# A change to a kernel

A Trainium2 kernel in raw Bass. Each change is traced through the code before it is run; then its result is given, and at the end why.

## The inputs

From the reference program:

~~~python
kernel_name = 'mk_decoder_preln_d2_seqx_r4_218c71'
~~~

The reference program's inputs, by name, type and shape:

~~~text
x: float32 [16, 256, 256]
ctx_1024: float32 [16, 256, 256]
fside_Bx1xSxS2_0: float32 [16, 1, 256, 256]
L0_attn_Wq: float32 [16, 256, 64]
L0_attn_Wk: float32 [16, 256, 64]
L0_attn_Wv: float32 [16, 256, 64]
L0_attn_Wo: float32 [16, 64, 256]
L0_attn_bq: float32 [16, 64]
L0_attn_bk: float32 [16, 64]
L0_attn_bv: float32 [16, 64]
L0_attn_bo: float32 [256]
L0_xattn_Wq: float32 [1024, 256]
L0_xattn_Wk: float32 [1024, 256]
L0_xattn_Wv: float32 [1024, 256]
L0_xattn_Wo: float32 [256, 1024]
L0_ffn_norm_weight: float32 [256]
L0_ffn_gate_w: float32 [8, 256]
L0_ffn_w1: float32 [8, 512, 256]
L0_ffn_b1: float32 [8, 512]
L0_ffn_w2: float32 [8, 256, 512]
L0_ffn_b2: float32 [8, 256]
L1_attn_w_qkv: float32 [768, 256]
L1_attn_w_out: float32 [256, 256]
L1_xattn_Wq: float32 [256, 256]
L1_xattn_bq: float32 [256]
L1_xattn_Wk: float32 [256, 256]
L1_xattn_bk: float32 [256]
L1_xattn_Wv: float32 [256, 256]
L1_xattn_bv: float32 [256]
L1_ffn_w_q: float32 [256, 512]
L1_ffn_w_k: float32 [256, 512]
L1_ffn_w_gate: float32 [256, 64]
L1_ffn_value_experts: float32 [8, 8, 256, 64]
L1_ffn_output_experts: float32 [8, 8, 64, 256]
~~~

## The kernel

This version passes the check below. Parts that the changes do not touch are left out, as marked.

~~~python
from contextlib import ExitStack
import concourse.bass as bass
from concourse import mybir
ALU = mybir.AluOpType
ACT = mybir.ActivationFunctionType
F32 = mybir.dt.float32
X = mybir.AxisListType.X
P = 128
D = 256
DC = D // P
S = 256
ST = S // P
# ... lines 13 to 17 left out
def late(g, n):
    return not isinstance(g, int) or g >= n
# ... lines 20 to 33 left out
def lagged(b, s, d, steps):
    back = s - d
    at = back % steps
    over = (at - back) // steps
    if isinstance(b, int):
        n = b * steps + back
        if n < 0 or n >= B * steps:
            return None
        return n, at, b - over
    return b * steps + back, at, (b - over if over else b)
def constants(nc, c):
    with nc.semaphore("s_zero") as filled, nc.semaphore("s_const") as const_ready, \
# ... lines 46 to 48 left out
        def _(pool):
            nc.gpsimd.memset(c.ident[:], 0.0).then_inc(filled, 1)
            nc.gpsimd.memset(c.causal[:], 0.0).then_inc(filled, 1)
            nc.gpsimd.memset(c.causal_min[:], 0.0).then_inc(filled, 1)
            nc.gpsimd.memset(c.keep[:], 1.0).then_inc(filled, 1)
# ... lines 54 to 89 left out
def batch_stats(nc, dve, c, stats, b):
# ... lines 91 to 94 left out
        last = nc.vector.bn_stats(c.bn[:, i, :], c.x[:, bass.ds(b * ST + i, 1), :].rearrange("p a d -> p (a d)"))
# ... lines 96 to 99 left out
        last = nc.vector.bn_aggr(c.mv2[:, i, :], c.bn[:, i, :])
    last.then_inc(stats, 1)
    dve.wait_ge(stats, 3 * b + 2)
    nc.vector.tensor_scalar(c.mv[:, bass.ds(b * ST, ST), :].rearrange("p a d -> p (a d)"),
                            c.mv2[:].rearrange("p a d -> p (a d)"), 1.0, None, ALU.mult).then_inc(stats, 1)
def attention(nc, c, tag, w_pairs, wo, load_next, cross=False, causal=False, bias=None, bo=None):
    PAIRS = 8
    LAST = 4
    with ExitStack() as ctx:
        sb = lambda name, shape: ctx.enter_context(nc.sbuf_tensor(f"{tag}_{name}", shape, F32))
        ps = lambda name: ctx.enter_context(nc.psum_tensor(f"{tag}_{name}", [P, 512], F32))
# ... lines 111 to 114 left out
        xn = sb("xn", [P, ST, D])
        xnT = sb("xnT", [P, DC, S])
        if cross:
# ... lines 118 to 125 left out
        pr = sb("pr", [P, 4, ST, S])
        prT = sb("prT", [P, 4, ST, S])
        zT = sb("zT", [P, 2, S])
        mx = sb("mx", [P, 2, ST])
        nmx = sb("nmx", [P, 2, ST])
        sums = sb("sums", [P, 4, ST])
        inv = sb("inv", [P, 4, ST])
        ps_q, ps_kv, ps_z, ps_out = ps("ps_q"), ps("ps_kv"), ps("ps_z"), ps("ps_out")
        ps_s = [ps("ps_s0"), ps("ps_s1")]
        ps_t = [ps("ps_t0"), ps("ps_t1")]
# ... lines 136 to 150 left out
        exped = sem("exped")
# ... lines 152 to 159 left out
        biased = sem("biased")
        stats = sem("stats")
        block = ctx.enter_context(nc.Block())
        def steps(eng, slot):
# ... lines 164 to 171 stand in the diff
                        sp.wait_ge(mask_ready, b)
# ... lines 173 to 178 stand in the diff
            @block.gpsimd
            def _(pool):
                def batch(b):
                    pool.wait_ge(ctx_in, 16 * b + 16)
                    if late(b, 1):
                        pool.wait_ge(proj, 2 * PAIRS * b)
# ... lines 185 to 190 left out
        def _(pe):
            c.wait_weights(pe, tag)
            def turn_x(b):
                pe.wait_ge(xn_ready, b + 1)
                if late(b, 1):
                    pe.wait_ge(q_ready, PAIRS * b)
                for dc in range(DC):
                    for i in range(ST):
                        last = nc.tensor.transpose(ps_q[:, dc * S + i * P:dc * S + (i + 1) * P],
                                                   xn[:, i, dc * P:(dc + 1) * P], c.ident[:])
                last.then_inc(xnT_ps, 1)
            def project(g, s, b):
# ... lines 203 to 210 left out
                if s == 0 and cross:
                    pe.wait_ge(ctx_ready, b + 1)
                src = ctxT if cross else xnT
# ... lines 214 to 223 left out
            def scores(g, s):
                pe.wait_ge(q_ready, g + 1)
                pe.wait_ge(k_ready, g + 1)
                for j in range(2):
                    if late(g, 1):
                        pe.wait_ge(maxed, 2 * g + j - 1)
                    for i in range(ST):
                        n = (i + 1) * P if causal else S
                        last = nc.tensor.matmul(ps_s[j][:, i * S:i * S + n], qT[:, s % 2, j, i * P:(i + 1) * P],
                                                kT[:, s % 2, 0:n], start=True, stop=True)
                    last.then_inc(scored, 1)
            def turn(g, s):
                for j in range(2):
# ... lines 237 to 239 left out
                    for i in range(ST):
                        for t in range(i + 1 if causal else ST):
                            last = nc.tensor.transpose(ps_t[j][:, t * S + i * P:t * S + (i + 1) * P],
# ... lines 243 to 283 left out
        def _(dve):
# ... lines 285 to 287 left out
            def normalise(b):
                if late(b, 1):
                    dve.wait_ge(xnT_ps, b)
                for i in range(ST):
                    n = b * ST + i
                    last = nc.vector.tensor_scalar(xn[:, i, :], c.x[:, bass.ds(n, 1), :].rearrange("p a d -> p (a d)"),
                                                   c.mv[:, bass.ds(n, 1), 0:1].rearrange("p a d -> p (a d)"),
                                                   rstd[:, bass.ds(n, 1)], ALU.subtract, ALU.mult)
# ... lines 296 to 300 left out
            def take_q(g, s):
# ... lines 302 to 304 left out
                for j in range(2):
                    if bias is not None:
                        last = nc.vector.tensor_scalar(qT[:, s % 2, j, :], ps_q[:, 0:S], bias["q"][:, s:s + 1],
                                                       c.half[:, j:j + 1], ALU.add, ALU.mult)
                    else:
                        last = nc.vector.tensor_scalar(qT[:, s % 2, j, :], ps_q[:, 0:S], c.half1[:, j:j + 1],
                                                       None, ALU.mult)
                last.then_inc(q_ready, 1)
            def row_max(g, s, j):
                dve.wait_ge(scored, 2 * g + j + 1)
                if late(g, 1):
                    dve.wait_ge(exped, 2 * g + j - 1)
                dve.sem_inc(c.waited, 1)
                for i in range(ST):
                    n = (i + 1) * P if causal else S
                    add = c.causal[:, (ST - 1 - i) * P:(ST - 1 - i) * P + n] if causal else mask[:, i, :]
                    last = nc.vector.tensor_tensor_reduce(sm[:, j, i, 0:n], ps_s[j][:, i * S:i * S + n], add, 1.0,
                                                          -3.0e38, ALU.add, ALU.max, mx[:, j, i:i + 1])
                last.then_inc(maxed, 1)
                dve.wait_ge(maxed, 2 * g + j + 1)
                nc.vector.tensor_scalar(nmx[:, j, :], mx[:, j, :], -1.0, None, ALU.mult).then_inc(negated, 1)
            def norm(g, s, j):
                r = 2 * (s % 2) + j
                dve.wait_ge(exped, 2 * g + j + 1)
                nc.vector.reciprocal(inv[:, r, :], sums[:, r, :]).then_inc(inverted, 1)
                dve.wait_ge(inverted, 2 * g + j + 1)
                for i in range(ST):
                    n = (i + 1) * P if causal else S
                    last = nc.vector.tensor_scalar(pr[:, r, i, 0:n], pr[:, r, i, 0:n], inv[:, r, i:i + 1], None, ALU.mult)
                last.then_inc(normed, 1)
            def take_z(g, s):
# ... lines 336 to 338 left out
                z = ps_z[:, (s % 2) * S:(s % 2 + 1) * S]
                if bias is not None:
                    nc.vector.tensor_scalar(zT[:, s % 2, :], z, bias["v"][:, s:s + 1], None, ALU.add).then_inc(zT_ready, 1)
                else:
                    nc.vector.tensor_copy(zT[:, s % 2, :], z).then_inc(zT_ready, 1)
            def add_to_x(b):
                dve.wait_ge(projected, PAIRS * b + PAIRS)
                xb = c.x[:, bass.ds(b * ST, ST), :].rearrange("p a d -> p (a d)")
                nc.vector.tensor_tensor(xb, xb, ps_out[:], ALU.add).then_inc(out_read, 1)
                dve.wait_ge(out_read, b + 1)
                if bo is not None:
                    for i in range(ST):
                        xt = c.x[:, bass.ds(b * ST + i, 1), :].rearrange("p a d -> p (a d)")
                        last = nc.vector.tensor_tensor(xt, xt, bo[:], ALU.add)
                    last.then_inc(biased, 1)
# ... lines 354 to 367 stand in the diff
                if at := lagged(b, s, 3, PAIRS):
                    take_z(at[0], at[1])
                if s == 2 and (not isinstance(b, int) or b + 1 < B):
                    normalise(b + 1)
                if (at := lagged(b, s, 4, PAIRS)) and at[1] == PAIRS - 1:
# ... lines 373 to 376 left out
        def _(act):
            nc.scalar.activation(rstd[:], c.mv[:, :, 1:2].rearrange("p a d -> p (a d)"), ACT.Sqrt,
                                 bias=c.eps[:]).then_inc(rstd_s, 1)
            c.wait_small(act, tag)
            def take_xT(b):
                act.wait_ge(xnT_ps, b + 1)
                nc.scalar.copy(xnT[:].rearrange("p c s -> p (c s)"), ps_q[:]).then_inc(xnT_ready, 1)
            def take_kv(g, s):
# ... lines 385 to 387 left out
                if bias is not None:
                    nc.scalar.activation(kT[:, s % 2, :], ps_kv[:, 0:S], ACT.Identity,
                                         bias=bias["k"][:, s:s + 1]).then_inc(k_ready, 1)
                else:
                    nc.scalar.copy(kT[:, s % 2, :], ps_kv[:, 0:S]).then_inc(k_ready, 1)
                if late(g, 4):
                    act.wait_ge(z_done, g - 3)
                nc.scalar.copy(v[:, s % 4, :, :].rearrange("p i m -> p (i m)"), ps_kv[:, S:2 * S]).then_inc(v_ready, 1)
            def exponentials(g, s, j):
# ... lines 397 to 400 left out
                for i in range(ST):
                    n = (i + 1) * P if causal else S
                    last = nc.scalar.activation(pr[:, r, i, 0:n], sm[:, j, i, 0:n], ACT.Exp, bias=nmx[:, j, i:i + 1],
                                                accum_out=sums[:, r, i:i + 1])
                last.then_inc(exped, 1)
            def take_prT(g, s, j):
# ... lines 407 to 410 left out
                if causal:
                    nc.scalar.copy(prT[:, r, 0, :], ps_t[j][:, 0:S])
                    nc.scalar.copy(prT[:, r, 1, P:S], ps_t[j][:, S + P:2 * S]).then_inc(prT_ready, 1)
                else:
                    nc.scalar.copy(prT[:, r, :, :].rearrange("p t s -> p (t s)"), ps_t[j][:]).then_inc(prT_ready, 1)
            def slot(b, s):
                if at := lagged(b, s, 0, PAIRS):
                    take_kv(at[0], at[1])
                if at := lagged(b, s, 1, PAIRS):
                    exponentials(at[0], at[1], 0)
                if at := lagged(b, s, 2, PAIRS):
                    take_prT(at[0], at[1], 0)
                if at := lagged(b, s, 1, PAIRS):
                    exponentials(at[0], at[1], 1)
                if s == PAIRS - 1 and (not isinstance(b, int) or b + 1 < B):
                    take_xT(b + 1)
                if at := lagged(b, s, 2, PAIRS):
# ... lines 428 to 430 left out
def experts(nc, c, tag, w1, w2, gate_w, b1, b2, norm_w, load_next):
    E, FC, LAST = 8, 4, 1
    with ExitStack() as ctx:
        sb = lambda name, shape: ctx.enter_context(nc.sbuf_tensor(f"{tag}_{name}", shape, F32))
        ps = lambda name: ctx.enter_context(nc.psum_tensor(f"{tag}_{name}", [P, 512], F32))
# ... lines 436 to 556 left out
        def _(dve):
# ... lines 558 to 560 left out
            nc.vector.tensor_tensor(ms[:], rstd[:], rstd[:], ALU.mult).then_inc(root, 1)
            dve.wait_ge(root, 6)
            nc.vector.tensor_tensor(ms[:], ms[:], c.mv[:, :, 1:2].rearrange("p a d -> p (a d)"), ALU.mult).then_inc(root, 1)
# ... lines 564 to 566 left out
            nc.vector.tensor_tensor(ms[:], ms[:], rstd[:], ALU.mult).then_inc(root, 1)
# ... lines 568 to 577 left out
            def add_y(b):
# ... lines 579 to 587 left out
                xb = c.x[:, bass.ds(b * ST, ST), :].rearrange("p a d -> p (a d)")
                nc.vector.tensor_tensor(xb, xb, y[:].rearrange("p a d -> p (a d)"), ALU.add).then_inc(summed, 1)
            def choose(b):
# ... lines 591 to 600 left out
                for r in range(2):
# ... lines 602 to 606 left out
                    if r == 0:
                        done(nc.vector.scalar_tensor_tensor(logits[:], one[:, 0], NEG_MIN, logits[:], ALU.mult, ALU.add))
                done(nc.vector.tensor_tensor(diff[:], top[:, 1, :], top[:, 0, :], ALU.subtract))
                dve.wait_ge(ex_ready, b + 1)
                nc.vector.tensor_scalar(wt[:, 0, :], ex[:], 1.0, None, ALU.add).then_inc(weighed, 1)
# ... lines 612 to 614 left out
                nc.vector.tensor_tensor(wt[:, 1, :], wt[:, 0, :], ex[:], ALU.mult).then_inc(weighed, 1)
                dve.wait_ge(weighed, 5 * b + 3)
                for r in range(2):
                    last = nc.vector.tensor_tensor(part[:, r], one[:, r], wt[:, r, :].unsqueeze(2).broadcast_to([P, ST, E]), ALU.mult)
                    last.then_inc(weighed, 1)
                dve.wait_ge(weighed, 5 * b + 5)
                done(nc.vector.tensor_tensor(mix[:, :, 0:E], part[:, 0], part[:, 1], ALU.add))
                assert k == PICKS
            def take_mixT(b):
# ... lines 624 to 629 left out
                xb = c.x[:, bass.ds(b * ST, ST), :].rearrange("p a d -> p (a d)")
                nc.vector.tensor_tensor(xb, xb, ps_m[:], ALU.add).then_inc(summed, 1)
            def add_expert(g, s, b):
                for i in range(ST):
# ... lines 634 to 636 left out
                    nc.vector.scalar_tensor_tensor(xt, ps_o[i][:, 0:D], mix[:, i, s:s + 1], xt, ALU.mult, ALU.add).then_inc(summed, 1)
# ... lines 638 to 654 left out
        def _(act):
            act.wait_ge(root, 3)
            nc.scalar.activation(rstd[:], c.mv[:, :, 1:2].rearrange("p a d -> p (a d)"), ACT.Sqrt, bias=c.eps[:]).then_inc(root, 1)
            act.wait_ge(root, 7)
            nc.scalar.activation(ms[:], ms[:], ACT.Sqrt, bias=rms_eps[:]).then_inc(root, 1)
# ... lines 660 to 665 left out
            def gelu(g, s):
                for f in range(FC):
                    act.wait_ge(h_ps, FC * g + f + 1)
                    if late(g, 2) and f == 0:
                        act.wait_ge(o_ps, 2 * g - 2)
# ... lines 671 to 683 stand in the diff
            run_steps(act, E, slot, LAST)
def small_heads(nc, c, tag, w_qk, w_v, load_next, softmax, bq=None, bk=None, bv=None, w_out=None):
    STEPS, J, HD, W = 4, 4, 16, 32
    V_LAG = 3 if softmax else 2
    B_LAG = V_LAG + 1
    LAST = B_LAG if softmax else B_LAG + 2
    SW = ST * S if softmax else 3 * P
    with ExitStack() as ctx:
        sb = lambda name, shape: ctx.enter_context(nc.sbuf_tensor(f"{tag}_{name}", shape, F32))
        ps = lambda name: ctx.enter_context(nc.psum_tensor(f"{tag}_{name}", [P, 512], F32))
        sem = lambda name: ctx.enter_context(nc.semaphore(f"{tag}_{name}"))
        rstd = sb("rstd", [P, TILES])
        xn = sb("xn", [P, ST, D])
        xnT = sb("xnT", [P, DC, S])
        qk = sb("qk", [P, 2, 2, S])
        split = sb("split", [P, 2, J, S])
        vp = sb("vp", [P, STEPS, ST, J, W])
        wT = sb("wT", [P, 2, J, SW])
        zT = sb("zT", [P, 2, S])
        den = sb("den", [P, ST, J])
        inv = sb("inv", [P, ST, J])
        if softmax:
            ctx_stage = sb("ctx_stage", [P, DC, S])
            ctxT = sb("ctxT", [P, DC, S])
            nmx = sb("nmx", [P, J, ST])
            pr = sb("pr", [P, J, ST, S])
            o = sb("o", [P, ST, J, HD])
        else:
# ... lines 712 to 720 stand in the diff
        xnT_ready = sem("xnT_ready")
        ctx_in = sem("ctx_in")
        ctx_ready = sem("ctx_ready")
        proj = sem("proj")
# ... lines 725 to 732 left out
        exped = sem("exped")
        turned = sem("turned")
        w_even = sem("w_even")
        w_odd = sem("w_odd")
# ... lines 737 to 740 left out
        o_ready = sem("o_ready")
        oT_ps = sem("oT_ps")
        oT_ready = sem("oT_ready")
        out_ps = sem("out_ps")
        added = sem("added")
        stats = sem("stats")
# ... lines 747 to 759 stand in the diff
            @block.gpsimd
            def _(pool):
                def batch(b):
                    pool.wait_ge(ctx_in, 16 * b + 16)
# ... lines 764 to 771 left out
        def _(pe):
            c.wait_weights(pe, tag)
            src = ctxT if softmax else xnT
            def turn_x(b):
# ... lines 776 to 778 left out
                for dc in range(DC):
                    for i in range(ST):
                        last = nc.tensor.transpose(ps_v[:, dc * S + i * P:dc * S + (i + 1) * P],
                                                   xn[:, i, dc * P:(dc + 1) * P], c.ident[:])
                last.then_inc(xnT_ps, 1)
            def project(g, s, b):
# ... lines 785 to 787 left out
                if s == 0:
                    pe.wait_ge(xnT_ready, b + 1)
                    if softmax:
# ... lines 791 to 793 left out
                for w in range(2):
                    for dc in range(DC):
                        last = nc.tensor.matmul(ps_qk[:, w * S:(w + 1) * S], w_qk[:, h, w, dc, :],
                                                (xnT if w == 0 else src)[:, dc, :], start=(dc == 0), stop=(dc == DC - 1))
                last.then_inc(proj, 1)
                if s == 0:
                    for i in range(ST):
                        for dc in range(DC):
                            last = nc.tensor.matmul(ps_v[:, i * D:(i + 1) * D], src[:, dc, i * P:(i + 1) * P],
                                                    w_v[:, dc, :], start=(dc == 0), stop=(dc == DC - 1))
                    last.then_inc(v_ps, 1)
# ... lines 805 to 830 stand in the diff
                pe.wait_ge(v_ready, g + 1)
                pe.wait_ge(w_even, 2 * g + 2)
# ... lines 833 to 838 stand in the diff
                        last = nc.tensor.matmul(ps_z[W * j:W * (j + 1), q0:S], vp[:, s, t, j, :],
                                                wT[:, s % 2, j, t * S:t * S + S - q0], start=(t == 0), stop=(t == ST - 1),
                                                tile_position=(0, W * j))
# ... lines 842 to 873 stand in the diff
                    if softmax and (at := lagged(b, s, 2, STEPS)):
                        turn(at[0], at[1], j)
                if s == STEPS - 1 and (not isinstance(b, int) or b + 1 < B):
# ... lines 877 to 887 stand in the diff
            run_steps(pe, STEPS, slot, LAST)
        @block.vector
        def _(dve):
            nc.vector.memset(vp[:], 0.0).then_inc(filled, 1)
# ... lines 892 to 898 left out
            def normalise(b):
                if late(b, 1):
                    dve.wait_ge(xnT_ps, b)
                for i in range(ST):
                    n = b * ST + i
                    last = nc.vector.tensor_scalar(xn[:, i, :], c.x[:, bass.ds(n, 1), :].rearrange("p a d -> p (a d)"),
                                                   c.mv[:, bass.ds(n, 1), 0:1].rearrange("p a d -> p (a d)"),
                                                   rstd[:, bass.ds(n, 1)], ALU.subtract, ALU.mult)
                last.then_inc(xn_ready, 1)
            def features(g, s, b):
# ... lines 909 to 912 left out
                nc.vector.tensor_scalar(low[:], ps_qk[:], 0.0, None, ALU.min).then_inc(phi_s, 1)
                dve.wait_ge(phi_s, 2 * n + 2)
                if late(g, STEPS):
                    dve.wait_ge(scored, J * g - 2 * J)
                nc.vector.scalar_tensor_tensor(qk[:, s // 2].rearrange("p w s -> p (w s)"), ps_qk[:], 0.0, low[:],
                                               ALU.max, ALU.add).then_inc(qk_ready, 1)
            def take_v(g, s, b):
# ... lines 920 to 922 left out
                for i in range(ST):
                    got = ps_v[:, i * D + s * J * HD:i * D + (s + 1) * J * HD].rearrange("p (j e) -> p j e", j=J)
                    if bv is not None:
                        last = nc.vector.tensor_tensor(vp[:, s, i, :, 0:HD], got,
                                                       bv[:, s * J * HD:(s + 1) * J * HD].rearrange("p (j e) -> p j e", j=J), ALU.add)
# ... lines 928 to 930 left out
            def apart(g, s, b):
                dve.wait_ge(qk_ready, 2 * b + s // 2 + 1)
                if late(g, 2):
                    dve.wait_ge(scored, J * g - J)
                which, mask = (0, c.head16) if softmax else (1, c.head16k)
                for j in range(J):
                    m = J * (s % 2) + j
                    last = nc.vector.tensor_scalar(split[:, s % 2, j, :], qk[:, s // 2, which, :], mask[:, m:m + 1], None, ALU.mult)
                last.then_inc(split_ready, 1)
            def row_max(g, s, j):
# ... lines 941 to 960 stand in the diff
                dve.wait_ge(den_s, 2 * g + 1)
                nc.vector.reciprocal(inv[:], den[:]).then_inc(den_s, 1)
                dve.wait_ge(den_s, 2 * g + 2)
                if softmax:
                    if late(g, 1):
                        dve.wait_ge(added, g)
                    dst = o[:]
                else:
                    if s == 0 and late(g, STEPS):
                        dve.wait_ge(oT_ps, b)
                    dst = o_all[:, :, s * J * HD:(s + 1) * J * HD].rearrange("p i (j e) -> p i j e", j=J)
                for i in range(ST):
                    last = nc.vector.tensor_tensor(dst[:, i], z[:, i, :, 0:HD],
                                                   inv[:, i, :].unsqueeze(2).broadcast_to([P, J, HD]), ALU.mult)
                last.then_inc(o_ready, 1)
                if softmax:
                    dve.wait_ge(o_ready, g + 1)
                    xs = c.x[:, bass.ds(b * ST, ST), s * J * HD:(s + 1) * J * HD]
                    nc.vector.tensor_tensor(xs, xs, o[:].rearrange("p i j e -> p i (j e)"), ALU.add).then_inc(added, 1)
                    if s == STEPS - 1:
                        dve.wait_ge(added, g + 1)
                        batch_stats(nc, dve, c, stats, b)
# ... lines 983 to 989 stand in the diff
                if at := lagged(b, s, 0, STEPS):
                    if not softmax and s % 2 == 0:
# ... lines 992 to 997 stand in the diff
                            row_max(at[0], at[1], j)
                        else:
# ... lines 1000 to 1007 stand in the diff
                    normalise(b + 1)
            normalise(0)
            run_steps(dve, STEPS, slot, LAST)
        @block.scalar
        def _(act):
            nc.scalar.activation(rstd[:], c.mv[:, :, 1:2].rearrange("p a d -> p (a d)"), ACT.Sqrt,
                                 bias=c.eps[:]).then_inc(root, 1)
            c.wait_weights(act, tag)
            def take_xT(b):
                act.wait_ge(xnT_ps, b + 1)
                nc.scalar.copy(xnT[:].rearrange("p c s -> p (c s)"), ps_v[:]).then_inc(xnT_ready, 1)
            def take_qk(g, s, b):
# ... lines 1020 to 1022 left out
                if softmax:
                    act.wait_ge(proj, n + 1)
                    if late(g, STEPS):
                        act.wait_ge(scored, J * g - 2 * J)
                    for w, bias in enumerate((bq, bk)):
                        last = nc.scalar.activation(qk[:, s // 2, w, :], ps_qk[:, w * S:(w + 1) * S], ACT.Identity,
                                                    bias=bias[:, s // 2:s // 2 + 1])
                    last.then_inc(qk_ready, 1)
                else:
                    act.wait_ge(phi_s, 2 * n + 1)
                    nc.scalar.activation(low[:], low[:], ACT.Exp).then_inc(phi_s, 1)
            def exponentials(g, s, j):
                act.wait_ge(maxed, J * g + j + 1)
# ... lines 1036 to 1048 stand in the diff
                    act.wait_ge(backed, g - 1)
                nc.scalar.copy(zT[:, s % 2, :], ps_z[:, 0:S]).then_inc(zT_ready, 1)
            def slot(b, s):
                if at := lagged(b, s, 0, STEPS):
                    take_qk(*at)
                if softmax:
                    for j in range(J):
# ... lines 1056 to 1059 left out
                if s == STEPS - 1 and (not isinstance(b, int) or b + 1 < B):
                    take_xT(b + 1)
                if at := lagged(b, s, V_LAG, STEPS):
                    take_z(at[0], at[1])
                if w_out is not None and (at := lagged(b, s, B_LAG + 1, STEPS)) and at[1] == STEPS - 1:
# ... lines 1065 to 1071 stand in the diff
    STEPS, E, HEADS, LAST = 4, 8, 8, 5
    K = 4
    with ExitStack() as ctx:
        sb = lambda name, shape: ctx.enter_context(nc.sbuf_tensor(f"{tag}_{name}", shape, F32))
        ps = lambda name: ctx.enter_context(nc.psum_tensor(f"{tag}_{name}", [P, 512], F32))
        sem = lambda name: ctx.enter_context(nc.semaphore(f"{tag}_{name}"))
        rstd = sb("rstd", [P, TILES])
        xn = sb("xn", [P, ST, D])
# ... lines 1080 to 1093 left out
        nmx = sb("nmx", [P, 2, ST])
        pr = sb("pr", [P, 4, ST, S])
# ... lines 1096 to 1098 left out
        zT = sb("zT", [P, 2, S])
# ... lines 1100 to 1102 left out
        ps_qk, ps_s, ps_t, ps_g, ps_z, ps_out = (ps(n) for n in ("ps_qk", "ps_s", "ps_t", "ps_g", "ps_z", "ps_out"))
        ps_v = [ps("ps_v0"), ps("ps_v1")]
# ... lines 1105 to 1121 left out
        exped = sem("exped")
# ... lines 1123 to 1134 left out
        added = sem("added")
# ... lines 1136 to 1139 left out
        def _(sp):
            load_next(sp)
            def batch(b):
                sp.wait_ge(added, b + 1)
# ... lines 1144 to 1153 left out
        def _(pe):
# ... lines 1155 to 1217 left out
            def back(g, s):
                pe.wait_ge(zT_ready, g + 1)
                for i in range(ST):
                    last = nc.tensor.transpose(ps_z[:, S + i * P:S + (i + 1) * P], zT[:, s % 2, i * P:(i + 1) * P], c.ident[:])
                last.then_inc(backed, 1)
# ... lines 1223 to 1232 left out
            def output(g, s, k, b):
                j, i = k // 2, k % 2
                pe.wait_ge(zgT_ready, K * g + k + 1)
                if s == 0 and k == 0 and late(g, STEPS):
                    pe.wait_ge(added, b)
# ... lines 1238 to 1271 left out
        def _(dve):
# ... lines 1273 to 1303 left out
            def cut_piece(g, s):
                if late(g, STEPS):
                    dve.wait_ge(kept, g - STEPS + 1)
                nc.vector.tensor_scalar(gm_step[:, s], gm[:].rearrange("p (i h) e -> p i h e", i=ST)[:, :, 2 * s:2 * s + 2, :],
                                        1.0, None, ALU.mult).then_inc(piece, 1)
# ... lines 1309 to 1313 left out
            def gate_v(g, s, k):
# ... lines 1315 to 1318 left out
                nc.vector.tensor_tensor(gv[:, k % 2], ps_v[i][:].rearrange("p (e k) -> p e k", e=E),
                                        gm_step[:, s, i, j, :].unsqueeze(2).broadcast_to([P, E, 64]), ALU.mult).then_inc(v_gated, 1)
            def sum_v(g, s, k):
# ... lines 1322 to 1325 left out
                nc.vector.tensor_reduce(v[:, s, i, 64 * j:64 * j + 64], gv[:, k % 2].rearrange("p e k -> p k e"), X,
                                        ALU.add).then_inc(v_ready, 1)
            def row_max(g, s, j):
                dve.wait_ge(scored, 2 * g + j + 1)
                if late(g, 1):
                    dve.wait_ge(exped, 2 * g + j - 1)
                dve.sem_inc(c.waited, 1)
                for i in range(ST):
                    n = (i + 1) * P
                    add = c.causal_min[:, (ST - 1 - i) * P:(ST - 1 - i) * P + n]
# ... lines 1336 to 1339 left out
                nc.vector.tensor_scalar(nmx[:, j, :], mx[:, j, :], -1.0, None, ALU.mult).then_inc(negated, 1)
            def norm(g, s, j):
                r = 2 * (s % 2) + j
                dve.wait_ge(exped, 2 * g + j + 1)
                nc.vector.reciprocal(inv[:, r, :], sums[:, r, :]).then_inc(inverted, 1)
                dve.wait_ge(inverted, 2 * g + j + 1)
                for i in range(ST):
                    n = (i + 1) * P
                    last = nc.vector.tensor_scalar(pr[:, r, i, 0:n], pr[:, r, i, 0:n], inv[:, r, i:i + 1], None, ALU.mult)
                last.then_inc(normed, 1)
            def take_z(g):
# ... lines 1351 to 1353 left out
                nc.vector.tensor_copy(z[:].rearrange("p i m -> p (i m)"), ps_z[:, S:2 * S]).then_inc(z_ready, 1)
            def gate_z(g, s, k):
# ... lines 1356 to 1360 left out
                nc.vector.tensor_tensor(zg[:, k % 2], z[:, i, 64 * j:64 * j + 64].unsqueeze(1).broadcast_to([P, E, 64]),
                                        gm_late[:, s, i, j, :].unsqueeze(2).broadcast_to([P, E, 64]), ALU.mult).then_inc(zg_ready, 1)
            def add_to_x(b):
                dve.wait_ge(out_ps, K * STEPS * (b + 1))
                xb = c.x[:, bass.ds(b * ST, ST), :].rearrange("p a d -> p (a d)")
                nc.vector.tensor_tensor(xb, xb, ps_out[:], ALU.add).then_inc(added, 1)
# ... lines 1367 to 1394 left out
        def _(act):
            act.wait_ge(root, 1)
            nc.scalar.activation(rstd[:], c.mv[:, :, 1:2].rearrange("p a d -> p (a d)"), ACT.Sqrt,
                                 bias=c.eps[:]).then_inc(root, 1)
            def take_xT(b):
                act.wait_ge(xnT_ps, b + 1)
                nc.scalar.copy(xnT[:].rearrange("p c s -> p (c s)"), ps_qk[:]).then_inc(xnT_ready, 1)
# ... lines 1402 to 1407 left out
            def take_qk(g, s):
# ... lines 1409 to 1413 left out
                nc.scalar.copy(kT[:, s % 2, :], ps_qk[:, S:2 * S]).then_inc(q_ready, 1)
            def exponentials(g, s, j):
# ... lines 1416 to 1423 left out
                last.then_inc(exped, 1)
            def take_prT(g, s, j):
# ... lines 1426 to 1430 left out
                nc.scalar.copy(prT[:, r, 1, P:S], ps_t[:, S + P:2 * S]).then_inc(prT_ready, 1)
            def take_zT(g, s):
# ... lines 1433 to 1435 left out
                nc.scalar.copy(zT[:, s % 2, :], ps_z[:, 0:S]).then_inc(zT_ready, 1)
            def take_zgT(g, k):
# ... lines 1438 to 1440 left out
                nc.scalar.copy(zgT[:, k % 2].rearrange("p e s -> p (e s)"), ps_g[:]).then_inc(zgT_ready, 1)
# ... lines 1442 to 1498 left out
def program(nc, dram, out, phases=6):
# ... lines 1500 to 1503 left out
    with ExitStack() as ctx:
# ... lines 1505 to 1514 left out
        c.ident = sb("ident", [P, P])
        c.causal = sb("causal", [P, 2 * P])
        c.causal_min = sb("causal_min", [P, 2 * P])
        c.keep = sb("keep", [P, 3 * P])
# ... lines 1519 to 1600 left out
        attention(nc, c, "a0", a0_w, a0_wo, load_c0, causal=True,
                  bias={"q": a0_bq, "k": a0_bk, "v": a0_bv}, bo=a0_bo)
# ... lines 1603 to 1633 left out
~~~

## The check

Each version is built for the chip and then run in the instruction-level simulator with its race detector on. The run must end, and the outputs must be finite and agree with the reference within bounds. A version can fail by a data race, a semaphore race, a deadlock, NaN or inf, wrong values, a read of memory that it has not written, or a refusal by the build. The simulator fills memory that was never written with NaN and refuses most reads of bytes that still belong to an earlier tile. The race detector takes semaphore waits and drains, with what follows from them, as order. Queue order serves between TensorE's matmuls and transposes, except in the row-tile case below; on another engine it does not order a compute instruction's write after an earlier compute instruction's read, whatever the distance. It also counts as data races, when nothing orders them, two engines on one PSUM bank and 32-partition quadrant, reads included; two matmuls from different row tiles of one tiling mode into one bank and quadrant; and two Pool instructions in which different Q7 cores both read or both write the same 16 partitions, the cores being counted from each operand's start partition. A wait on an engine's compute instruction covers its earlier compute instructions. Most reads of SBUF or PSUM bytes last written under another tensor's name are refused, padding included.

## Change 1, to the kernel above

~~~diff
--- before.py
+++ after.py
@@ -164,8 +164,9 @@
             run_steps(eng, PAIRS, slot, LAST)
         @block.sync
         def _(sp):
-            load_next(sp)
-            if cross:
+            if not cross:
+                load_next(sp)
+            else:
                 def batch(b):
                     if late(b, 1):
                         sp.wait_ge(ctx_ready, b)
@@ -173,6 +174,7 @@
                     sp.dma_start(ctx_stage[:], c.dram["ctxT"][:, bass.ds(b, 1), :, :].rearrange("p a c s -> p (a c) s")).then_inc(ctx_in, 16)
                     sp.dma_start(mask_stage[:], c.dram["mask"][:, bass.ds(b, 1), :, :].rearrange("p a c s -> p (a c) s")).then_inc(mask_in, 16)
                 batch(0)
+                load_next(sp)
                 with sp.Fori(1, B) as b:
                     batch(b)
         if cross:
@@ -354,14 +356,14 @@
                     dve.wait_ge(biased, b + 1)
                 batch_stats(nc, dve, c, stats, b)
             def slot(b, s):
+                if at := lagged(b, s, 2, PAIRS):
+                    norm(at[0], at[1], 1)
                 if at := lagged(b, s, 0, PAIRS):
                     take_q(at[0], at[1])
                 if at := lagged(b, s, 1, PAIRS):
                     if at[1] == 0 and cross:
                         take_mask(at[2])
                     row_max(at[0], at[1], 0)
-                if at := lagged(b, s, 2, PAIRS):
-                    norm(at[0], at[1], 1)
                 if at := lagged(b, s, 1, PAIRS):
                     row_max(at[0], at[1], 1)
                     norm(at[0], at[1], 0)
@@ -671,13 +673,13 @@
                     nc.scalar.activation(hT[:, s % 2, f, :], ps_h[f][:, 0:S], ACT.Gelu,
                                          bias=b1[:, FC * s + f:FC * s + f + 1]).then_inc(h_ready, 1)
             def slot(b, s):
+                if at := lagged(b, s, 0, E):
+                    gelu(at[0], at[1])
                 if s == 0 and late_batch(b):
                     act.wait_ge(pick_s, PICKS * b + PICKS - 1)
                     if late(b, 1):
                         act.wait_ge(weighed, 5 * b)
                     nc.scalar.activation(ex[:], diff[:], ACT.Exp).then_inc(ex_ready, 1)
-                if at := lagged(b, s, 0, E):
-                    gelu(at[0], at[1])
                 if s == E - 1 and (not isinstance(b, int) or b + 1 < B):
                     take_tT(b + 1)
             take_tT(0)
@@ -712,9 +714,10 @@
             low = sb("low", [P, 2 * S])
             o_all = sb("o_all", [P, ST, D])
             oT = sb("oT", [P, DC, S])
-        ps_qk, ps_v, ps_z, ps_b = ps("ps_qk"), ps("ps_v"), ps("ps_z"), ps("ps_b")
-        ps_s = [ps("ps_s0"), ps("ps_s1")]
-        ps_t = [ps("ps_t0"), ps("ps_t1")]
+        ps_qk, ps_v = ps("ps_qk"), ps("ps_v")
+        ps_s = [ps(f"ps_s{j}") for j in range(J)]
+        ps_z = ps("ps_z")
+        ps_t = ps("ps_t")
         root = sem("root")
         xn_ready = sem("xn_ready")
         xnT_ps = sem("xnT_ps")
@@ -747,13 +750,15 @@
         block = ctx.enter_context(nc.Block())
         @block.sync
         def _(sp):
-            load_next(sp)
-            if softmax:
+            if not softmax:
+                load_next(sp)
+            else:
                 def batch(b):
                     if late(b, 1):
                         sp.wait_ge(ctx_ready, b)
                     sp.dma_start(ctx_stage[:], c.dram["ctxT"][:, bass.ds(b, 1), :, :].rearrange("p a c s -> p (a c) s")).then_inc(ctx_in, 16)
                 batch(0)
+                load_next(sp)
                 with sp.Fori(1, B) as b:
                     batch(b)
         if softmax:
@@ -805,26 +810,26 @@
             def scores(g, s, j):
                 if j == 0:
                     pe.wait_ge(split_ready, g + 1)
-                if late(g, 1) or j >= 2:
+                if late(g, 1):
                     if softmax:
-                        pe.wait_ge(exped, J * g + j - 1)
+                        pe.wait_ge(exped, J * g + j - J + 1)
                     else:
-                        pe.wait_ge((w_even, w_odd)[j % 2], 2 * g + j // 2)
+                        pe.wait_ge((w_even, w_odd)[j % 2], 2 * g - 1 + j // 2)
                 for i in range(ST):
                     if softmax:
-                        last = nc.tensor.matmul(ps_s[j % 2][:, i * S:(i + 1) * S], split[:, s % 2, j, i * P:(i + 1) * P],
+                        last = nc.tensor.matmul(ps_s[j][:, i * S:(i + 1) * S], split[:, s % 2, j, i * P:(i + 1) * P],
                                                 qk[:, s // 2, 1, :], start=True, stop=True)
                     else:
-                        last = nc.tensor.matmul(ps_s[j % 2][:, i * S:(i + 1) * S - i * P], split[:, s % 2, j, i * P:(i + 1) * P],
+                        last = nc.tensor.matmul(ps_s[j][:, i * S:(i + 1) * S - i * P], split[:, s % 2, j, i * P:(i + 1) * P],
                                                 qk[:, s // 2, 0, i * P:S], start=True, stop=True)
                 last.then_inc(scored, 1)
             def turn(g, s, j):
                 pe.wait_ge(exped, J * g + j + 1)
-                if late(g, 1) or j >= 2:
-                    pe.wait_ge((w_even, w_odd)[j % 2], 2 * g + j // 2)
+                if late(g, 1) or j:
+                    pe.wait_ge((w_odd, w_even)[j % 2], 2 * g + (j + 1) // 2)
                 for i in range(ST):
                     for t in range(ST):
-                        last = nc.tensor.transpose(ps_t[j % 2][:, t * S + i * P:t * S + (i + 1) * P],
+                        last = nc.tensor.transpose(ps_t[:, t * S + i * P:t * S + (i + 1) * P],
                                                    pr[:, j, i, t * P:(t + 1) * P], c.ident[:])
                 last.then_inc(turned, 1)
             def values(g, s):
@@ -833,6 +838,7 @@
                 pe.wait_ge(w_odd, 2 * g + 2)
                 if late(g, 1):
                     pe.wait_ge(zT_ready, g)
+                    pe.wait_ge(o_ready, g)
                 for t in range(ST):
                     q0 = 0 if softmax else t * P
                     for j in range(J):
@@ -842,32 +848,32 @@
                 last.then_inc(z_done, 1)
             def back(g, s):
                 pe.wait_ge(zT_ready, g + 1)
-                if late(g, 1):
-                    pe.wait_ge(o_ready, g)
-                for i in range(ST):
-                    last = nc.tensor.transpose(ps_b[:, i * P:(i + 1) * P], zT[:, s % 2, i * P:(i + 1) * P], c.ident[:])
+                for i in range(ST):
+                    last = nc.tensor.transpose(ps_z[:, S + i * P:S + (i + 1) * P], zT[:, s % 2, i * P:(i + 1) * P], c.ident[:])
                 last.then_inc(backed, 1)
             def turn_o(b):
                 pe.wait_ge(o_ready, STEPS * b + STEPS)
                 if late(b, 1):
-                    pe.wait_ge(oT_ready, b)
+                    pe.wait_ge(added, b)
                 for dc in range(DC):
                     for i in range(ST):
-                        last = nc.tensor.transpose(ps_t[0][:, dc * S + i * P:dc * S + (i + 1) * P],
+                        last = nc.tensor.transpose(ps_t[:, dc * S + i * P:dc * S + (i + 1) * P],
                                                    o_all[:, i, dc * P:(dc + 1) * P], c.ident[:])
                 last.then_inc(oT_ps, 1)
             def output(b):
                 pe.wait_ge(oT_ready, b + 1)
-                if late(b, 1):
-                    pe.wait_ge(added, b)
                 for i in range(ST):
                     for dc in range(DC):
-                        last = nc.tensor.matmul(ps_t[1][:, i * D:(i + 1) * D], oT[:, dc, i * P:(i + 1) * P],
+                        last = nc.tensor.matmul(ps_t[:, i * D:(i + 1) * D], oT[:, dc, i * P:(i + 1) * P],
                                                 w_out[:, dc, :], start=(dc == 0), stop=(dc == DC - 1))
                 last.then_inc(out_ps, 1)
             def slot(b, s):
                 if at := lagged(b, s, 0, STEPS):
                     project(*at)
+                if at := lagged(b, s, B_LAG, STEPS):
+                    back(at[0], at[1])
+                if w_out is not None and (at := lagged(b, s, B_LAG + 1, STEPS)) and at[1] == STEPS - 1:
+                    turn_o(at[2])
                 for j in range(J):
                     if at := lagged(b, s, 1, STEPS):
                         scores(at[0], at[1], j)
@@ -877,11 +883,7 @@
                     turn_x(b + 1)
                 if at := lagged(b, s, V_LAG, STEPS):
                     values(at[0], at[1])
-                if at := lagged(b, s, B_LAG, STEPS):
-                    back(at[0], at[1])
                 if w_out is not None:
-                    if (at := lagged(b, s, B_LAG + 1, STEPS)) and at[1] == STEPS - 1:
-                        turn_o(at[2])
                     if (at := lagged(b, s, B_LAG + 2, STEPS)) and at[1] == STEPS - 1:
                         output(at[2])
             turn_x(0)
@@ -941,20 +943,20 @@
                 dve.wait_ge(scored, J * g + j + 1)
                 if late(g, 1):
                     dve.wait_ge(exped, J * g + j - J + 1)
-                nc.vector.tensor_reduce(nmx[:, j, :], ps_s[j % 2][:].rearrange("p (i s) -> p i s", i=ST), X, ALU.max,
+                nc.vector.tensor_reduce(nmx[:, j, :], ps_s[j][:].rearrange("p (i s) -> p i s", i=ST), X, ALU.max,
                                         negate=True).then_inc(maxed, 1)
             def take_odd(g, s, j):
                 dve.wait_ge(turned, J * g + j + 1)
                 if late(g, 2):
                     dve.wait_ge(z_done, g - 1)
-                nc.vector.tensor_copy(wT[:, s % 2, j, :], ps_t[1][:]).then_inc(w_odd, 1)
+                nc.vector.tensor_copy(wT[:, s % 2, j, :], ps_t[:]).then_inc(w_odd, 1)
             def keep_past(g, s, j):
                 dve.wait_ge(scored, J * g + j + 1)
                 if late(g, 2):
                     dve.wait_ge(z_done, g - 1)
-                nc.vector.tensor_tensor(wT[:, s % 2, j, :], ps_s[j % 2][:, 0:SW], c.keep[:], ALU.mult).then_inc((w_even, w_odd)[j % 2], 1)
+                nc.vector.tensor_tensor(wT[:, s % 2, j, :], ps_s[j][:, 0:SW], c.keep[:], ALU.mult).then_inc((w_even, w_odd)[j % 2], 1)
             def finish(g, s, b):
-                z = ps_b[:, 0:ST * P].rearrange("p (i j w) -> p i j w", i=ST, j=J)
+                z = ps_z[:, S:2 * S].rearrange("p (i j w) -> p i j w", i=ST, j=J)
                 dve.wait_ge(backed, g + 1)
                 nc.vector.tensor_scalar(den[:], z[:, :, :, HD:HD + 1].rearrange("p i j w -> p i (j w)"), 1e-6, None,
                                         ALU.max).then_inc(den_s, 1)
@@ -983,7 +985,7 @@
             def add_output(b):
                 dve.wait_ge(out_ps, b + 1)
                 xb = c.x[:, bass.ds(b * ST, ST), :].rearrange("p a d -> p (a d)")
-                nc.vector.tensor_tensor(xb, xb, ps_t[1][:], ALU.add).then_inc(added, 1)
+                nc.vector.tensor_tensor(xb, xb, ps_t[:], ALU.add).then_inc(added, 1)
                 dve.wait_ge(added, b + 1)
                 batch_stats(nc, dve, c, stats, b)
             def slot(b, s):
@@ -992,6 +994,8 @@
                         features(*at)
                     take_v(*at)
                     apart(*at)
+                if at := lagged(b, s, B_LAG, STEPS):
+                    finish(*at)
                 for j in range(J):
                     if at := lagged(b, s, 1, STEPS):
                         if softmax:
@@ -1000,8 +1004,6 @@
                             keep_past(at[0], at[1], j)
                     if softmax and j % 2 and (at := lagged(b, s, 2, STEPS)):
                         take_odd(at[0], at[1], j)
-                if at := lagged(b, s, B_LAG, STEPS):
-                    finish(*at)
                 if w_out is not None and (at := lagged(b, s, B_LAG + 2, STEPS)) and at[1] == STEPS - 1:
                     add_output(at[2])
                 if s == 1 and (not isinstance(b, int) or b + 1 < B):
@@ -1036,13 +1038,13 @@
                 if late(g, 1):
                     act.wait_ge(turned, J * g + j - J + 1)
                 for i in range(ST):
-                    last = nc.scalar.activation(pr[:, j, i, :], ps_s[j % 2][:, i * S:(i + 1) * S], ACT.Exp, bias=nmx[:, j, i:i + 1])
+                    last = nc.scalar.activation(pr[:, j, i, :], ps_s[j][:, i * S:(i + 1) * S], ACT.Exp, bias=nmx[:, j, i:i + 1])
                 last.then_inc(exped, 1)
             def take_even(g, s, j):
                 act.wait_ge(turned, J * g + j + 1)
                 if late(g, 2):
                     act.wait_ge(z_done, g - 1)
-                nc.scalar.copy(wT[:, s % 2, j, :], ps_t[0][:]).then_inc(w_even, 1)
+                nc.scalar.copy(wT[:, s % 2, j, :], ps_t[:]).then_inc(w_even, 1)
             def take_z(g, s):
                 act.wait_ge(z_done, g + 1)
                 if late(g, 2):
@@ -1065,7 +1067,7 @@
                     act.wait_ge(oT_ps, at[2] + 1)
                     if late(at[2], 1):
                         act.wait_ge(out_ps, at[2])
-                    nc.scalar.copy(oT[:].rearrange("p c s -> p (c s)"), ps_t[0][:]).then_inc(oT_ready, 1)
+                    nc.scalar.copy(oT[:].rearrange("p c s -> p (c s)"), ps_t[:]).then_inc(oT_ready, 1)
             take_xT(0)
             run_steps(act, STEPS, slot, LAST)
 def gated_heads(nc, c, tag, w_qk, w_gate, w_val, w_out, load_next):
~~~

### Trace

1. Hunks in order.
   - attention sync: `load_next(sp)` moves after `batch(0)` when `cross`.
   - attention DVE slot: `norm(…, 1)` moves ahead of `take_q` (inv, pr, exped, inverted, normed).
   - experts ACT slot: `gelu` moves ahead of the `ex` Exp (hT, ps_h, ex, ex_ready).
   - small_heads PSUM: ps_b and the ps_s/ps_t pairs become four ps_s, one ps_z, one ps_t.
   - small_heads sync: as the first hunk, when softmax.
   - `scores`, `turn`: new bank indices and wait counts on exped, w_even, w_odd.
   - `values` gains an o_ready wait; `back` loses it and writes ps_z columns S:2S.
   - `turn_o`, `output`: both on ps_t; the added wait moves to `turn_o`.
   - PE slot: `back` and `turn_o` move ahead of the scores. DVE slot: `finish` moves ahead of row_max/keep_past.
   - Readers in DVE and ACT are renamed to ps_s[j], ps_t, ps_z.

2. PSUM space: ps_qk, ps_v, four ps_s, ps_z, ps_t make 8 tensors of 512 fp32, one 2 KiB bank each. The Trainium skill's PSUM page gives 8 banks, so they fit exactly. The old count was also 1+1+1+1+2+2 = 8.

3. ps_s under softmax. `scores(g,j)` waits `exped >= J*g + j - J + 1`. For g=1, j=0 that is 1, `exponentials(0,0)`; for g=1, j=3 it is 4, `exponentials(0,3)`. That read followed `maxed`, so the DVE read of the same bank is finished too. For g=0 the banks are fresh and each j has its own. No overlap.

4. ps_s without softmax. The wait is `2 * g - 1 + j // 2` on the parity semaphore. After group g-1, j=0 w_even is 2(g-1)+1 = 2g-1; after j=2 it is 2g. w_odd gives the same for j=1 and 3. For g=1: 1, 1, 2, 2. All match `keep_past(g-1, j)`. Its read of 0:384 is covered by the writes 0:256 and 256:384.

5. The single ps_t under softmax. `turn(g,j)` waits `(w_odd, w_even)[j % 2] >= 2 * g + (j + 1) // 2`.
   - j=0: w_odd >= 2g, `take_odd(g-1,3)`.
   - j=1: w_even >= 2g+1, `take_even(g,0)`.
   - j=2: w_odd >= 2g+1, `take_odd(g,1)`.
   - j=3: w_even >= 2g+2, `take_even(g,2)`.
   
   Each is the immediately preceding reader. g=0, j=0 skips the wait on a fresh bank. An ACT read and the following DVE read are separated by the intervening `turned`. Each semaphore has one producer in this mode.

6. Can the serial ps_t close a cycle? In slot n PE issues scores(n-1,0), turn(n-2,0), scores(n-1,1), turn(n-2,1) and so on. `turn(n-2,1)` needs `take_even(n-2,0)`. If ACT runs exponentials(n-1,0) first, that needs row_max(n-1,0) and turned(n-2,0), both from already issued PE work. DVE then runs row_max(n-1,1) on scores(n-1,1), which PE issued before turn 1, then take_odd 1. turn 2 follows, exponentials 2 needs row_max 2 after take_odd 1, then take_even 2 releases turn 3. The ACT loop lines are left out, but either order of the two calls inside a j works. No cycle.

7. ps_z is now shared: columns 0:S by `values`, read by ACT `take_z`; columns S:2S by `back`, read by DVE `finish`. Is any pair of engines on it at once?
   - `back(g)` waits `zT_ready >= g+1`, so take_z(g) has finished reading.
   - `values(g)` waits `zT_ready >= g` and `o_ready >= g`, so finish(g-1) has finished.
   - take_z(g) waits z_done(g), behind that o_ready wait, so ACT does not meet DVE.
   - `back(g)` against finish(g-1): the dropped wait stands in `values(g)`, earlier on the PE queue.
   
   No bank conflict is left.

8. Do start flags damage sums in the shared bank? The skill's PSUM page says a first_mm clears bits of the whole bank in its quadrants, not data. `values` issues t=0 for the four quadrants, then t=1, with no `back` between them. The transpose data in S:2S is already consumed. Without softmax, t=1 adds on 128:256 where t=0 set bits. Values stay right. All row tiles here are row 0.

9. Buffers in `finish` that leaned on the removed wait: `inv` is read by the tensor_tensor of group g-1 and rewritten by the reciprocal of g on DVE. Order comes from o_ready(g-1) to values(g), then back(g), then `backed >= g+1`. It still holds. `den` is held by the den_s wait. `o` is held by added.

10. Cycle check for the moved `back` and `finish`. `back(n-B_LAG)` at the head of PE slot n needs take_z from ACT slot n-1, which needs values from PE slot n-1 and exponentials fed by DVE slot n-1. `finish` in DVE slot n comes after take_v and apart, fed by project(n), issued before `back`. `values(n-V_LAG)` at the end of PE slot n needs finish(n-B_LAG), now early in DVE slot n. Every edge goes back in time.

11. o_all, at b=1 without softmax: B_LAG=3. finish(4) sits in slot 7 and waits `oT_ps >= 1`. `turn_o(0)` has lag 4 with at[1]=3, also slot 7, after back(4) and needing o_ready >= 4 from finish(3) in slot 6. It is issued without finish(4), so both proceed. Drain for the last batch: group 4B-1 with lag 5 needs LAST = B_LAG+2 = 5, as set.

12. ps_t without softmax: turn_o(b) waits `added >= b`, so add_output(b-1) has read output(b-1). ACT copies after oT_ps; `output(b)` waits `oT_ready >= b+1`; add_output waits out_ps. The chain is closed, and the removed added wait in `output` is implied by turn_o(b).

13. attention `norm(n-2,1)` at the slot head waits `exped >= 2(n-2)+2`, exponentials(n-2,1) in ACT slot n-1. That follows take_prT(n-3,0), which needs norm(n-3,0) from DVE slot n-2. Could this need take_q(n), now behind norm? The ACT prefix uses projection n-1, scores n-2, turn n-3. turn_x(b+1) needs q_ready of pair 8b+7, before which its DVE slot waits on ACT only for exponentials 8b+5 from ACT slot 8b+6. No visible edge returns. The PE slot body is left out. Increment order stays (g,0) at slot g+1, (g,1) at slot g+2, so 2g+j+1 is right. mx and sm reuse still hang on exped.

14. experts: gelu(8b) now precedes ex(b), while `choose(b)` waits ex_ready. gelu needs h_ps of 8b and `o_ps >= 2g-2`, i.e. group 8b-2, whose result needs additions from earlier DVE slots. A cycle would need PE to await mix(b) before the first h matmuls of the batch. Those PE and DVE lines are left out; nothing printed has it, and hidden layer matmuls read tT, not mix. The waits guarding ex are unchanged.

15. Sync: `batch(0)` has no earlier stage to await and writes fresh stages with own semaphores ctx_in and mask_in. The body of load_next is left out; later batches still follow it as before. Earlier-phase bytes reused here are likewise reused by other engines' first instructions in the block, such as `memset(vp[:])`. No new dependence is visible.

16. Weighing: no certain fault is found. The riskiest new access is `back` into `ps_z[:, S:2S]` beside ACT and DVE readers, closed by `pe.wait_ge(o_ready, g)` in `values` with `zT_ready` in `back`. The remaining risk is the expert reorder against unprinted PE order, which would be a deadlock. The forecast is that the run passes.

Verdict before the run: it passes the check (chance of passing: 84 in 100).

### Result

The version passed the check.

## Why change 1 passed

A near version deadlocked:

~~~text
DeadlockException: Deadlock detected!
simulate(): machine quiescent with 42 timeline(s) still parked — deadlock:
  core 0 I-7732: parked on SemWait { wait: SyncWait { sync_type: semaphore, id: 208, ant_name: Some("l1_o_ready"), wait_mode: sem_ge_imm, wait_value: Some(5), wait_reg: None }, receive_overhead_ns: 29 }
  core 0 I-8371: parked on SemWait { wait: SyncWait { sync_type: semaphore, id: 209, ant_name: Some("l1_oT_ps"), wait_mode: sem_ge_imm, wait_value: Some(1), wait_reg: None }, receive_overhead_ns: 7 }
[cut]
~~~

From that version to this one:

~~~diff
--- before.py
+++ after.py
@@ -873,4 +873,6 @@
                 if at := lagged(b, s, B_LAG, STEPS):
                     back(at[0], at[1])
+                if w_out is not None and (at := lagged(b, s, B_LAG + 1, STEPS)) and at[1] == STEPS - 1:
+                    turn_o(at[2])
                 for j in range(J):
                     if at := lagged(b, s, 1, STEPS):
@@ -883,6 +885,4 @@
                     values(at[0], at[1])
                 if w_out is not None:
-                    if (at := lagged(b, s, B_LAG + 1, STEPS)) and at[1] == STEPS - 1:
-                        turn_o(at[2])
                     if (at := lagged(b, s, B_LAG + 2, STEPS)) and at[1] == STEPS - 1:
                         output(at[2])
~~~

The easiest break is a cycle in `small_heads` without softmax, where V_LAG is 2 and B_LAG is 3. The change puts `pe.wait_ge(o_ready, g)` into `values`. In slot 7 PE issues values(5), which waits for o_ready 5, and only finish(4) gives that. finish(4) has b=1 and s=0, so DVE first meets `dve.wait_ge(oT_ps, b)` with value 1. That comes from turn_o(0), also in PE slot 7 (lag 4, at[1]=3).

The version passes because `turn_o(at[2])` now stands before the scores and so before `values`. turn_o(0) itself needs only o_ready 4, given by finish(3) in slot 6.

The near version had `turn_o` after `values`. Its message fits: one instruction is parked on `l1_o_ready` at 5 and another on `l1_oT_ps` at 1. The message names no engine. The printed wait on o_ready that can have value 5 is the PE wait in `values`. Value 1 on oT_ps fits the DVE wait in `finish` and also the ACT wait before the copy to `oT`, but ACT meets take_z(5) first, and that waits for values(5), so the parked one is the DVE wait. In the kernel before the change, the o_ready wait stood in `back`; at slot 7 back(4) waited for 4, so the order was harmless there.

The deciding rule comes from the code: each engine meets its waits in program order, so a wait must not precede, on its own engine, an instruction that its release depends on.

On a chip. No chip run of this version is shown, and a pass in the simulator leaves that open.

The trace in hindsight. Step 11 comes closest: it places finish(4) and turn_o(0) in slot 7 and sees that turn_o(0) needs only o_ready >= 4. It leaves out values(5), the third member of the cycle, and the place of `turn_o` before it, so the decisive order was not closed.

Step 10 leaves an edge out of "Every edge goes back in time": values(5) waits on finish(4), which waits on turn_o(0), all in slot 7. Only issue order inside PE's slot breaks that cycle.

Steps 6, 13, 14 and 15 leaned in part on left-out lines. The pass settles their doubts about a deadlock in the simulator, the expert reorder included. Step 16 ranked the ps_z access as riskiest, while the near run shows the position of `turn_o` was.

To carry over. When a wait moves into an instruction issued earlier on its engine, follow what releases it through the other engine, here across a batch boundary, and check that every producer on the first engine is issued before the wait.
